# Two-layer sequence model with cross attention, top-k context attention and state-space block

A Trainium2 kernel in Tile, and a series of changes to it. Each change is traced through the code, then its result is given.

`program` keeps the residual stream `c.x` in SBUF and runs layer 0 (`l0_xattn`, `l0_attn`, `l0_ffn`) and then layer 1 (context attention, state-space block, attention, quantised feed-forward), each with its own SBUF and PSUM pools. TensorE matmuls and transposes write PSUM tiles, ScalarE and VectorE move them to SBUF, and DMAs load weights and context and rearrange keys into `kts` and `kt`. In `l1_context` 32 units of (batch, half, head) pass through `scores`, `chosen` and `gathered`, while the generators `keys` and `gathered` are stepped in between so that the next batch's keys and the weighted context overlap the selection. Every read after a write and every reuse of a slot is ordered by semaphores derived from the tiles' accesses. A tag with `bufs=n` has n slots, and a further tile of the tag waits until an earlier one has had all its accesses.

## The inputs

The reference program's inputs, by name, type and shape:

~~~text
x: float32 [4, 256, 256]
ctx_768: float32 [4, 4096, 192]
mask_BxS2_bf1: bool [4, 4096]
mask_BxS_bf1: bool [4, 256]
L0_xattn_Wq: float32 [256, 256]
L0_xattn_Wk: float32 [192, 256]
L0_xattn_Wv: float32 [192, 256]
L0_xattn_Wo: float32 [256, 256]
L0_attn_Wq: float32 [256, 512]
L0_attn_Wk: float32 [256, 512]
L0_attn_Wv: float32 [256, 512]
L0_attn_Wo: float32 [512, 256]
L0_ffn_gate_W: float32 [8, 256]
L0_ffn_gate_b: float32 [8]
L0_ffn_wi_W: float32 [1024, 256]
L0_ffn_wi_b: float32 [1024]
L0_ffn_wo_W: float32 [256, 1024]
L0_ffn_wo_b: float32 [256]
L0_ffn_lora_A: float32 [8, 4, 256]
L0_ffn_lora_B: float32 [8, 1024, 4]
L1_xattn_Wq: float32 [256, 128]
L1_xattn_Wk: float32 [192, 128]
L1_xattn_Wv: float32 [192, 256]
L1_xattn_W_film_in: float32 [256, 512]
L1_xattn_b_film_in: float32 [512]
L1_xattn_W_film_out: float32 [256, 512]
L1_xattn_b_film_out: float32 [512]
L1_xattn_g_norm_in: float32 [256]
L1_xattn_b_norm_in: float32 [256]
L1_xattn_g_norm_out: float32 [256]
L1_xattn_b_norm_out: float32 [256]
L1_xattn_g_ffn: float32 [256]
L1_xattn_b_ffn: float32 [256]
L1_xattn_W1: float32 [256, 1024]
L1_xattn_b1: float32 [1024]
L1_xattn_W2: float32 [1024, 256]
L1_xattn_b2: float32 [256]
L1_xattn_log_dt: float32 [256]
L1_xattn_A_re: float32 [256, 64]
L1_xattn_A_im: float32 [256, 64]
L1_xattn_C_re: float32 [256, 64]
L1_xattn_C_im: float32 [256, 64]
L1_xattn_D_skip: float32 [256]
L1_xattn_mod_gate: float32 []
L1_attn_Wq: float32 [256, 256]
L1_attn_bq: float32 [256]
L1_attn_Wk: float32 [256, 256]
L1_attn_bk: float32 [256]
L1_attn_Wv: float32 [256, 256]
L1_attn_bv: float32 [256]
L1_attn_Wp: float32 [256, 256]
L1_attn_bp: float32 [256]
L1_ffn_weight: float32 [256, 256]
L1_ffn_bias: float32 [256]
L1_ffn_delta_w: float32 [256, 8]
L1_ffn_delta_act: float32 [1]
~~~

## The kernel

This version passes the check below. Parts that the changes do not touch are left out, as marked.

~~~python
import math
from contextlib import ExitStack
from functools import partial
import numpy as np
import concourse.bass as bass
import concourse.tile as tile
from concourse import mybir
from concourse.masks import make_identity
F32 = mybir.dt.float32
BF16 = mybir.dt.bfloat16
I32 = mybir.dt.int32
U32 = mybir.dt.uint32
U8 = mybir.dt.uint8
AF = mybir.ActivationFunctionType
ALU = mybir.AluOpType
AX = mybir.AxisListType
PSUM = bass.MemoryType.PSUM
P = 128
B, S, D = 4, 256, 256
NB = B * 2
G, DC = 4096, 192
GT = G // P
EPS = 1e-5
BIG = float(2.0 ** 100)
GAMMA = 0.99
MAGIC = 1.5 * 2.0 ** 23
TURN = [float(np.float32(2 * np.pi - 6.28125))]
TURN.append(2 * np.pi - 6.28125 - TURN[0])
TAKEN = -3.0e38
class Ctx:
    pass
def load(c, pool, name, shape, dt=F32):
    t = pool.tile(shape, dt, tag=name, name=name)
    c.nc.sync.dma_start(t, c.a[name])
    return t
def load_k(c, pool, name):
    k, n = c.a[name].shape
    t = pool.tile([P, k // P, n], F32, tag=name, name=name)
    c.nc.sync.dma_start(t, c.a[name].rearrange("(k p) n -> p k n", p=P))
    return t
def load_k192(c, pool, name):
    n = c.a[name].shape[1]
    t = pool.tile([P, 2, n], F32, tag=name, name=name)
    c.nc.sync.dma_start(t[:, 0, :], c.a[name][0:P, :])
    c.nc.sync.dma_start(t[0:64, 1, :], c.a[name][P:DC, :])
    return t
def load_bc(c, pool, name):
    n = c.a[name].shape[-1]
    t = pool.tile([P, n], F32, tag=name, name=name)
    c.nc.sync.dma_start(t, c.a[name].partition_broadcast(P))
    return t
def rsqrt(c, pool, var, n):
    nc = c.nc
    v = pool.tile([P, n], F32, tag="rs_v", name="rs_v")
    nc.vector.tensor_scalar(v, var, EPS, None, ALU.add)
    r = pool.tile([P, n], F32, tag="rs_r", name="rs_r")
    nc.scalar.activation(r, v, AF.Sqrt)
    y = pool.tile([P, n], F32, tag="rs_y", name="rs_y")
    nc.vector.reciprocal(y, r)
    t = pool.tile([P, n], F32, tag="rs_t", name="rs_t")
# ... lines 61 to 63 left out
    o = pool.tile([P, n], F32, tag="rs_o", name="rs_o")
    nc.vector.tensor_tensor(o, y, t, ALU.mult)
    return o
def layernorm(c, pool, out, src, n=NB):
    nc = c.nc
    mv = pool.tile([P, n, 2], F32, tag="ln_mv", name="ln_mv")
    for i in range(n):
        st = pool.tile([P, 6], F32, tag="ln_st", name="ln_st")
        nc.vector.bn_stats(st, src[:, i, :])
        nc.vector.bn_aggr(mv[:, i, :], st)
    rs = rsqrt(c, pool, mv[:, :, 1], n)
    for i in range(n):
        nc.vector.tensor_scalar(
            out[:, i, :], src[:, i, :], mv[:, i, 0:1], rs[:, i : i + 1], ALU.subtract, ALU.mult
        )
def to_channels(c, psum, out, src, n=NB, gain=None, bias=None):
    nc = c.nc
    for k in range(2):
        for i0 in range(0, n, 4):
            m = min(4, n - i0)
            ps = psum.tile([P, 512], F32, tag="mm", name="ps_t")
# ... lines 85 to 93 left out
def normed_channels(c, pool, psum):
    xnT = pool.tile([P, 2, B * S], F32, tag="xnT", name="xnT")
    with c.tc.tile_pool(name="norm", bufs=1) as tmp:
        xn = tmp.tile([P, NB, D], F32, tag="xn", name="xn")
        layernorm(c, tmp, xn, c.x)
        to_channels(c, psum, xnT, xn)
    return xnT
def attn_finish(c, pool, psum, o_ps, on):
    nc = c.nc
    o_sb = pool.tile([P, S], F32, tag="o_sb", name="o_sb")
    nc.scalar.copy(o_sb, o_ps)
    den = psum.tile([P, 512], F32, tag="mm", name="den")
    nc.tensor.matmul(den[:, :S], c.sel, o_sb, start=True, stop=True)
    rec = pool.tile([P, S], F32, tag="o_rec", name="o_rec")
    nc.vector.reciprocal(rec, den[:, :S])
    nc.vector.tensor_tensor(on, o_sb, rec, ALU.mult)
def add_projected(c, psum, b, ons, wo, bias=None):
    nc = c.nc
    n = len(ons)
    for tt in range(2):
        ps = psum.tile([P, 512], F32, tag="mm", name="ps_wo")
# ... lines 115 to 120 left out
        if bias is not None:
            nc.gpsimd.tensor_tensor(xi, xi, bias, ALU.add)
def l0_xattn_weights(c, pool):
    w = Ctx()
    w.wk = load_kk(c, pool, "x0_wk", c.nc.scalar)
    w.mu = pool.tile([64, S], U8, tag="mu", name="mu")
    c.nc.sync.dma_start(w.mu, c.a["gmask"].rearrange("b (a k) -> (b a) k", k=S))
    w.wq = load_k(c, pool, "x0_wq")
    w.wv = load_kk(c, pool, "x0_wv")
    w.wo = load_k(c, pool, "x0_wo")
    return w
def mask_rows(c, pool, mu):
    nc = c.nc
    mf = pool.tile([64, S], F32, tag="mf", name="mf")
    nc.vector.tensor_scalar(mf, mu, 1.0, BIG, ALU.subtract, ALU.mult)
    nc.sync.dma_start(c.mrow.rearrange("b (a k) -> (b a) k", k=S), mf)
def context_keys(c, pool, b, c4, queue=None):
    t = pool.tile([P, 1536], F32, tag="ctxT", name="ctxT")
    (queue or c.nc.sync).dma_start(t, c.a["ctxT"][b, c4])
    return t
def load_kk(c, pool, name, queue=None):
    n = c.a[name].shape[1]
    t = pool.tile([P, 2, n], F32, tag=name, name=name)
    queue = queue or c.nc.sync
    queue.dma_start(t[:, 0, :], c.a[name][0:P, :])
    for i in range(2):
        queue.dma_start(t[64 * i : 64 * i + 64, 1, :], c.a[name][P:DC, :])
    return t
def l0_xattn(c, w):
    nc, tc = c.nc, c.tc
    W = 17
    LEAD = 18
    with ExitStack() as es:
        one = es.enter_context(tc.tile_pool(name="x0_one", bufs=1))
        ring = es.enter_context(tc.tile_pool(name="x0_ring", bufs=7, space=PSUM))
        acc = es.enter_context(tc.tile_pool(name="x0_acc", bufs=1, space=PSUM))
        two = es.enter_context(tc.tile_pool(name="x0_two", bufs=2))
        def bank(name):
            return ring.tile([P, 512], F32, tag="mm", name=name)
        kts, vs, mexps = [], [], []
        for i in range(2):
            kt = one.tile([P, 2, G], F32, tag=f"kt{i}", name=f"kt{i}")
            kts.append(kt)
            v = one.tile([P, GT * 8 * W + 16], F32, tag=f"v{i}", name=f"v{i}")
            vs.append(v)
            m = one.tile([P, 2, P], F32, tag=f"mexp{i}", name=f"mexp{i}")
            mexps.append(m)
        for j in range(2):
            nc.gpsimd.memset(kts[0][:, j, :], 1.0)
        def mask(b, gp):
            for i in range(2):
                nc.sync.dma_start(kts[gp][17:P:32, i, :], c.mrow[b].partition_broadcast(4))
        def keys(b, gp):
            gs = slice(gp * P, (gp + 1) * P)
            for c4 in range(4):
                ctxT = context_keys(c, two, b, c4, nc.scalar if (b, gp) == (0, 0) else nc.sync)
                pss = [bank("ps_k0"), bank("ps_k1")]
                for j, ps in enumerate(pss):
                    nc.tensor.matmul(ps, w.wk[:, 0, gs], ctxT[:, j * 512 : (j + 1) * 512], start=True, stop=False)
                for j, ps in enumerate(pss):
                    hs = slice(64 * j, 64 * j + 64)
                    nc.tensor.matmul(ps, w.wk[hs, 1, gs], ctxT[hs, 1024:1536], start=False, stop=True)
                ks = two.tile([P, 2, 512], F32, tag="ks", name="ks")
                for j, ps in enumerate(pss):
                    nc.scalar.copy(ks[:, j, :], ps)
                for i in range(2):
                    for h in range(4):
                        r = 64 * i + 16 * h
                        nc.sync.dma_start(
                            kts[gp][32 * h : 32 * h + 16, i, c4 * 1024 : (c4 + 1) * 1024],
                            ks[r : r + 16].rearrange("p j n -> p (j n)"),
                        )
                yield
        def values(b, gp):
            v = vs[gp]
            gs = slice(gp * P, (gp + 1) * P)
            for c4 in range(4):
                ctxT = context_keys(c, two, b, c4)
                pss = [bank("ps_v0"), bank("ps_v1")]
                for i in range(4):
                    ks = slice(i * P, (i + 1) * P)
                    for j, ps in enumerate(pss):
                        k0 = j * 512 + i * P
                        nc.tensor.matmul(ps[:, ks], ctxT[:, k0 : k0 + P], w.wv[:, 0, gs], start=True, stop=False)
                    for j, ps in enumerate(pss):
                        hs = slice(64 * j, 64 * j + 64)
                        nc.tensor.matmul(
                            ps[:, ks],
                            ctxT[hs, 1024 + i * P : 1024 + (i + 1) * P],
                            w.wv[hs, 1, gs],
                            start=False,
                            stop=True,
                        )
                for j, ps in enumerate(pss):
                    n0 = (8 * c4 + 4 * j) * 8
                    o = v[:, n0 * W : (n0 + 32) * W].rearrange("p (n d) -> p n d", d=W)
                    nc.scalar.copy(o[:, :, 0:16], ps.rearrange("p (n d) -> p n d", d=16))
                yield
        mask_rows(c, one, w.mu)
# ... lines 220 to 225 left out
        for j in range(2):
            nc.vector.memset(kts[1][:, j, :], 1.0)
        qas, qbs, mxs = {}, {}, {}
        def queries(u):
            b, g = divmod(u, 4)
            ps = bank("ps_q")
            for k in range(2):
                nc.tensor.matmul(
                    ps[:, :S],
                    w.wq[:, k, g * P : (g + 1) * P],
                    xnT[:, k, b * S : (b + 1) * S],
                    start=(k == 0),
                    stop=(k == 1),
                )
            q = two.tile([P, S], F32, tag="qa", name="qa")
            nc.vector.tensor_scalar(q, ps[:, :S], 0.25, c.cols[:, 3:4], ALU.mult, ALU.add)
            qas[u] = q
            mxs[u] = two.tile([P, 2, 4, 8], F32, tag="mx", name="mx")
        def with_largest(u):
            mexp = mexps[u % 2]
            nc.vector.tensor_reduce(
                mexp.rearrange("p t (h r) -> p t h r", r=32)[:, :, :, 16], mxs.pop(u), AX.X, ALU.max, negate=True
            )
            ps = bank("ps_m")
            for tt in range(2):
                nc.tensor.transpose(ps[:, tt * P : (tt + 1) * P], mexp[:, tt, :], c.ident)
            qb = two.tile([P, S], F32, tag="qb", name="qb")
            nc.vector.tensor_tensor(qb, ps[:, :S], qas.pop(u), ALU.add)
            qbs[u] = qb
        o_pss, late = {}, []
        def sums(k):
# ... lines 257 to 260 left out
            if n == 0:
                o_pss[u] = acc.tile([P, 512], F32, tag="o", name="o_ps")
# ... lines 263 to 274 left out
        def finish(u):
            b, g = divmod(u, 4)
            on = one.tile([P, S], F32, tag=f"on{g}", name=f"on{g}")
            attn_finish(c, two, ring, o_pss.pop(u)[:, :S], on)
            ons.append(on)
            if g == 3:
                add_projected(c, ring, b, ons, w.wo)
                ons.clear()
        def step(s, a):
            ew = {}
            for hp in range(2):
# ... lines 286 to 292 left out
                def weigh(k):
                    u, kp = s
                    for h, ps in ts.items():
                        hs = slice(32 * h, 32 * h + 32)
                        ks = slice((2 * kp + k) * P, (2 * kp + k + 1) * P)
                        nc.tensor.matmul(
                            ps[:, k * S : (k + 1) * S],
                            kts[u % 4 // 2][hs, u % 2, ks],
                            qbs[u][hs, :],
                            start=True,
                            stop=True,
                        )
# ... lines 305 to 317 left out
                if s:
                    weigh(1)
                    for h, ps in ts.items():
                        e = two.tile([P, 2, S], F32, tag=f"e{h}", name=f"e{h}")
# ... lines 322 to 358 left out
def ctx_channels(c, psum, out, cx):
    nc = c.nc
    ps = psum.tile([P, 512], F32, tag="mm", name="ps_c0")
    for i in range(4):
        nc.tensor.transpose(ps[:, i * P : (i + 1) * P], cx[:, i, 0:P], c.ident)
    nc.vector.tensor_copy(out[:, 0, :], ps)
    ps = psum.tile([P, 512], F32, tag="mm", name="ps_c1")
    for i in range(4):
        nc.tensor.transpose(ps[0:64, i * P : (i + 1) * P], cx[:, i, P:DC], c.ident)
    nc.scalar.copy(out[0:64, 1, :], ps[0:64, :])
def with_maxima(c, psum, mexp, qz, qz2):
    nc = c.nc
    ps = psum.tile([P, 512], F32, tag="mm", name="ps_m")
    for tt in range(2):
        nc.tensor.transpose(ps[:, tt * P : (tt + 1) * P], mexp[:, tt, :], c.ident)
    for h in range(4):
        hs = slice(32 * h, 32 * h + 32)
        nc.vector.tensor_tensor(qz2[hs, h, :], ps[hs, :S], qz[hs, h, :], ALU.add)
def l0_attn_weights(c, pool):
    w = Ctx()
    w.wq = load_k(c, pool, "a0_wq")
    w.wk = load_k(c, pool, "a0_wk")
    w.wv = load_k(c, pool, "a0_wv")
    w.wo = load_k(c, pool, "a0_wo")
    w.decay = load(c, pool, "decay", [P, 2, S])
    return w
def l0_attn(c, w, beside):
    nc, tc = c.nc, c.tc
    with ExitStack() as es:
        one = es.enter_context(tc.tile_pool(name="a0_one", bufs=1))
        big = es.enter_context(tc.tile_pool(name="a0_big", bufs=3, space=PSUM))
        psum = es.enter_context(tc.tile_pool(name="a0_ps", bufs=3, space=PSUM))
        acc = es.enter_context(tc.tile_pool(name="a0_acc", bufs=2, space=PSUM))
        xnT = normed_channels(c, one, psum)
        two = es.enter_context(tc.tile_pool(name="a0_two", bufs=2))
        zs = []
        for i in range(2):
            z = one.tile([P, 3, 4, S], F32, tag=f"z{i}", name=f"z{i}")
            nc.gpsimd.memset(z, 0.0)
            zs.append(z)
        def masked_scores(lhs, rhs, which, name):
            s0 = two.tile([P, 4, S], F32, tag=name + "0", name=name + "0")
            s1 = two.tile([P, 4, P], F32, tag=name + "1", name=name + "1")
            for hp in range(2):
                ps = big.tile([P, 2, S], F32, tag="big", name="ps_s0")
# ... lines 404 to 406 left out
            ps = big.tile([P, 4, P], F32, tag="big", name="ps_s1")
# ... lines 408 to 411 left out
        for b in range(B):
            kn = two.tile([P, 2, 512], F32, tag="kn", name="kn")
            vn = two.tile([P, 2, 512], F32, tag="vn", name="vn")
            for wt, dst in ((w.wk, kn), (w.wv, vn)):
                for tt in range(2):
                    ps = psum.tile([P, 512], F32, tag="mm", name="ps_n")
# ... lines 418 to 427 left out
            for g in range(4):
# ... lines 429 to 432 left out
                for i, wt in enumerate((w.wq, w.wk)):
                    ps = psum.tile([P, 512], F32, tag="mm", name="ps_qk")
# ... lines 435 to 442 left out
                    t = two.tile([P, S], F32, tag=f"qk{i}", name=f"qk{i}")
# ... lines 444 to 451 left out
                ps = acc.tile([P, 512], F32, tag="acc", name="ps_w")
# ... lines 453 to 459 left out
                ps = psum.tile([P, 512], F32, tag="mm", name="ps_u")
# ... lines 461 to 466 left out
                nu = two.tile([P, 2, P], F32, tag="nu", name="nu")
                nc.scalar.mul(nu, ps[:, 0:S].rearrange("p (t c) -> p t c", t=2), -1.0)
                z0, z1 = masked_scores(qt, z[:, 2, :, :], 0, "z")
                ps = acc.tile([P, 512], F32, tag="acc", name="ps_o")
                for h in range(4):
                    hs, hc = slice(32 * h, 32 * h + 32), slice(g * P + 32 * h, g * P + 32 * h + 32)
                    nc.tensor.matmul(ps[hs, 0:S], vn[:, 0, hc], z0[:, h, :], start=True, stop=False)
                    nc.tensor.matmul(ps[hs, 0:S], nu[:, 0, hs], p0[:, h, :], start=False, stop=False)
                    nc.tensor.matmul(ps[hs, P:S], vn[:, 1, hc], z1[:, h, :], start=False, stop=False)
                    nc.tensor.matmul(ps[hs, P:S], nu[:, 1, hs], p1[:, h, :], start=False, stop=True)
                oT = two.tile([P, S], F32, tag=f"oT{g}", name=f"oT{g}")
                nc.scalar.copy(oT, ps[:, 0:S])
# ... lines 479 to 482 left out
def l0_ffn_weights(c, pool):
    w = Ctx()
    w.ga = load_k(c, pool, "f0_ga")
    w.wi = load_k(c, pool, "f0_wi")
    w.wo = load_k(c, pool, "f0_wo")
    w.lb = load(c, pool, "f0_lb", [32, 1024])
    w.bi = load(c, pool, "f0_bi", [P, 8])
    w.bg = load_bc(c, pool, "f0_bg")
    w.bo = load_bc(c, pool, "f0_bo")
    w.iota = load_bc(c, pool, "iota8")
    return w
def l0_ffn(c, w):
    nc, tc = c.nc, c.tc
    with ExitStack() as es:
        one = es.enter_context(tc.tile_pool(name="f0_one", bufs=1))
        psum = es.enter_context(tc.tile_pool(name="f0_ps", bufs=6, space=PSUM))
        xnT = normed_channels(c, one, psum)
        two = es.enter_context(tc.tile_pool(name="f0_two", bufs=2))
        ps = psum.tile([P, NB, 40], F32, tag="mm", name="ps_g")
# ... lines 502 to 506 left out
        logits = one.tile([P, NB, 8], F32, tag="logits", name="logits")
        nc.vector.tensor_tensor(logits, ps[:, :, 0:8], w.bg.unsqueeze(1).to_broadcast([P, NB, 8]), ALU.add)
        low = one.tile([P, NB, 32], F32, tag="low", name="low")
        nc.scalar.copy(low, ps[:, :, 8:40])
        top = one.tile([P, NB, 8], F32, tag="top", name="top")
        idx = one.tile([P, NB, 8], U32, tag="idx", name="idx")
# ... lines 513 to 515 left out
        first = one.tile([P, NB], F32, tag="first", name="first")
        nc.vector.tensor_copy(first, idx[:, :, 0])
        hot = one.tile([P, NB, 8], F32, tag="hot", name="hot")
# ... lines 519 to 524 left out
        kept = one.tile([P, NB, 32], F32, tag="kept", name="kept")
# ... lines 526 to 531 left out
        keptT = one.tile([32, B * S], F32, tag="keptT", name="keptT")
        for half in range(2):
            ps = psum.tile([P, 512], F32, tag="mm", name="ps_kt")
# ... lines 535 to 537 left out
        for half in range(2):
            ts = slice(half * 512, (half + 1) * 512)
            hT = two.tile([P, 8, 512], F32, tag="hT", name="hT")
            for j in range(8):
                fs = slice(j * P, (j + 1) * P)
                ps = psum.tile([P, 512], F32, tag="mm", name="ps_h")
# ... lines 544 to 547 left out
            for i in range(4):
                ps = psum.tile([P, 512], F32, tag="mm", name="ps_o")
# ... lines 550 to 556 left out
def poly(nc, out, x, coefs):
    nc.vector.tensor_scalar(out, x, coefs[-1], None, ALU.mult)
    for k in coefs[-2::-1]:
        nc.vector.scalar_tensor_tensor(out, out, k, x, ALU.add, ALU.mult)
def nearest(nc, out, x, scale):
    nc.vector.tensor_scalar(out, x, scale, MAGIC, ALU.mult, ALU.add)
    nc.vector.tensor_scalar(out, out, MAGIC, None, ALU.subtract)
def exp_less(c, pool, x, less, shape, tag):
    nc = c.nc
    t = {n: pool.tile(shape, F32, tag=f"{tag}_{n}", name=f"{tag}_{n}") for n in ("x", "k", "r", "p", "o")}
# ... lines 567 to 571 left out
    bits = pool.tile(shape, I32, tag=f"{tag}_b", name=f"{tag}_b")
# ... lines 573 to 577 left out
def cmul(nc, out, a, b, tmp):
    (o0, o1), (a0, a1), (b0, b1) = out, a, b
    nc.vector.tensor_tensor(o0, a0, b0, ALU.mult)
    nc.vector.tensor_tensor(tmp, a1, b1, ALU.mult)
    nc.vector.tensor_tensor(o0, o0, tmp, ALU.subtract)
    nc.vector.tensor_tensor(o1, a0, b1, ALU.mult)
    nc.vector.tensor_tensor(tmp, a1, b0, ALU.mult)
    nc.vector.tensor_tensor(o1, o1, tmp, ALU.add)
def s4d_kernel(c, pool):
# ... lines 587 to 589 left out
    def new(name, shape=n2):
        return pool.tile(shape, F32, tag="s4_" + name, name="s4_" + name)
    def pair(name):
        t = pool.tile([P, 2, 2, 64], F32, tag="s4_" + name, name="s4_" + name)
        return t[:, 0, :, :], t[:, 1, :, :]
# ... lines 595 to 669 left out
def l1_context_weights(c, pool):
    w = Ctx()
    w.wq = load_k(c, pool, "x1_wq2")
    w.wk = load_kk(c, pool, "x1_wku")
    w.keep = load(c, pool, "x1_keep", [P, NB], dt=U8)
    return w
def l1_context(c, w):
    nc, tc = c.nc, c.tc
    units = [(b, tt, h) for b in range(B) for tt in range(2) for h in range(4)]
    bad = c.keep.tile([1, 1], I32, tag="bad", name="bad")
    with ExitStack() as es:
        one = es.enter_context(tc.tile_pool(name="x1_one", bufs=1))
        big = es.enter_context(tc.tile_pool(name="x1_big", bufs=2, space=PSUM))
        psum = es.enter_context(tc.tile_pool(name="x1_ps", bufs=1, space=PSUM))
        pst = es.enter_context(tc.tile_pool(name="x1_pt", bufs=2, space=PSUM))
        acc = es.enter_context(tc.tile_pool(name="x1_acc", bufs=1, space=PSUM))
        keep = one.tile([P, NB], F32, tag="keep", name="keep")
        nc.vector.tensor_copy(keep, w.keep)
        xT = one.tile([P, 2, B * S], F32, tag="xT", name="xT")
        with tc.tile_pool(name="x1_xt", bufs=1) as tmp:
            xt = tmp.tile([P, NB, D], F32, tag="xt", name="xt")
            layernorm(c, tmp, xt, c.x)
            nc.sync.dma_start(c.xt, xt)
            to_channels(c, psum, xT, xt)
        two = es.enter_context(tc.tile_pool(name="x1_two", bufs=2))
        four = es.enter_context(tc.tile_pool(name="x1_four", bufs=4))
        scs = es.enter_context(tc.tile_pool(name="x1_sc", bufs=8))
        ews = es.enter_context(tc.tile_pool(name="x1_e", bufs=16))
        kt = one.tile([P, 4, G // 2], F32, tag="kt", name="kt")
        for h in range(4):
            for r in (32, 96):
                nc.gpsimd.memset(kt[r : r + 32, h, :], 0.0)
        counts = one.tile([P, len(units), 4], F32, tag="counts", name="counts")
        def keys(b):
            for half in range(2):
                r = 64 * half + 32
                mrow = c.mrow[b : b + 1, half * (G // 2) : (half + 1) * (G // 2)]
                nc.sync.dma_start(kt[r : r + 1, :, :], mrow.unsqueeze(1).to_broadcast([1, 4, G // 2]))
            for c4 in range(4):
                ctxT = context_keys(c, two, b, c4)
                half, k0 = divmod(c4 * 1024, G // 2)
                for j in range(2):
                    hs = slice(64 * j, 64 * j + 64)
                    ps = psum.tile([P, 512], F32, tag="mm", name="ps_k")
                    nc.tensor.matmul(ps, w.wk[:, 0, :], ctxT[:, j * 512 : (j + 1) * 512], start=True, stop=False)
                    nc.tensor.matmul(ps, w.wk[hs, 1, :], ctxT[hs, 1024:1536], start=False, stop=True)
                    ks = two.tile([P, 512], F32, tag="ks", name="ks")
                    nc.scalar.copy(ks, ps)
                    for h in range(4):
                        nc.sync.dma_start(
                            kt[64 * half : 64 * half + 32, h, k0 + j * 512 : k0 + (j + 1) * 512],
                            ks[32 * h : 32 * h + 32, :],
                        )
                yield
        def queries(b):
            q = one.tile([P, 4, S], F32, tag="q", name="q")
            for h in range(4):
                ps = psum.tile([P, 512], F32, tag="mm", name="ps_q")
                for k in range(2):
                    nc.tensor.matmul(
                        ps[:, :S],
                        w.wq[:, k, h * P : (h + 1) * P],
                        xT[:, k, b * S : (b + 1) * S],
                        start=(k == 0),
                        stop=(k == 1),
                    )
                nc.vector.tensor_scalar(q[:, h, :], ps[:, :S], 32.0 ** -0.5, c.cols[:, 6:7], ALU.mult, ALU.add)
            return q
        qs, cxs = {}, {}
        def load_ctx(b):
            cxs[b] = []
            for c4 in range(4):
                t = four.tile([P, 8, DC], F32, tag="cx", name="cx")
                nc.sync.dma_start(
                    t, c.a["ctx"][b, c4 * 1024 : (c4 + 1) * 1024, :].rearrange("(n p) c -> p n c", p=P)
                )
                cxs[b].append(t)
        def scores(u):
            b, tt, h = units[u]
            sc = []
            for c4 in range(4):
                ps = big.tile([P, 2, 512], F32, tag="big", name="ps_s")
                for half in range(2):
                    hs = slice(64 * half, 64 * half + 64)
                    nc.tensor.matmul(
                        ps[:, half, :],
                        qs[b][hs, h, tt * P : (tt + 1) * P],
                        kt[hs, h, c4 * 512 : (c4 + 1) * 512],
                        start=True,
                        stop=True,
                    )
                t = scs.tile([P, 2, 512], F32, tag="sc", name="sc")
                nc.scalar.copy(t, ps)
                sc.append(t)
            return sc
        def chosen(u, sc):
            b, tt, h = units[u]
            cand = two.tile([P, 32, 8], F32, tag="cand", name="cand")
            for n in range(32):
                c4, i = divmod(n, 8)
                nc.vector.max(cand[:, n, :], sc[c4][:, i // 4, (i % 4) * P : (i % 4 + 1) * P])
            top = two.tile([P, 32], F32, tag="top", name="top")
            flat = cand.rearrange("p n k -> p (n k)")
# ... lines 773 to 777 left out
            neg = two.tile([P, 2], F32, tag="neg", name="neg")
            nc.vector.tensor_scalar(neg, top[:, 0:32:31], -1.0, None, ALU.mult)
            e = []
            for c4 in range(4):
                t = ews.tile([P, 2, 512], F32, tag="e", name="e")
# ... lines 783 to 785 left out
            e32 = two.tile([P, 32], F32, tag="e32", name="e32")
# ... lines 787 to 791 left out
            r = two.tile([P, 1], F32, tag="r", name="r")
# ... lines 793 to 795 left out
            diag = two.tile([P, P], F32, tag=f"diag{h}", name=f"diag{h}")
            nc.gpsimd.tensor_scalar(diag, c.ident, r, None, ALU.mult)
            return e, diag
        def gathered(b, tt, es):
            ps_c = acc.tile([P, 512], F32, tag="acc", name="ps_c")
            n = 0
            for c4 in range(4):
                for half in range(2):
                    ps = pst.tile([P, 512], F32, tag="pt", name="ps_w")
# ... lines 805 to 813 left out
                    wT = two.tile([P, 512], F32, tag="wT", name="wT")
                    nc.scalar.copy(wT, ps)
                    for i in range(4):
                        t, j = divmod(half * 16 + c4 * 4 + i, 8)
                        nc.tensor.matmul(
                            ps_c[:, :DC], wT[:, i * P : (i + 1) * P], cxs[b][t][:, j, :], start=(n == 0), stop=(n == 31)
                        )
                        n += 1
                yield
            o = two.tile([P, DC], F32, tag="o", name="o")
            nc.scalar.copy(o, ps_c[:, :DC])
            nc.sync.dma_start(c.cn[:, 2 * b + tt, :], o)
        for _ in keys(0):
            pass
        qs[0] = queries(0)
        load_ctx(0)
        sc = {0: scores(0), 1: scores(1)}
        group, late, more = [], iter(()), iter(())
        for u, (b, tt, h) in enumerate(units):
            group.append(chosen(u, sc.pop(u)))
            if u + 2 < len(units):
                if (u + 2) % 8 == 0:
                    for _ in more:
                        pass
                    qs[(u + 2) // 8] = queries((u + 2) // 8)
                sc[u + 2] = scores(u + 2)
            if u % 8 == 5 and b + 1 < B:
                more = keys(b + 1)
            for _ in range(4):
# ... lines 843 to 853 left out
        sums = one.tile([P, len(units)], F32, tag="sums", name="sums")
        nc.vector.tensor_reduce(sums, counts, AX.X, ALU.add)
        most = one.tile([P, 1], F32, tag="most", name="most")
        nc.vector.tensor_reduce(most, sums, AX.X, ALU.max)
        ps = psum.tile([P, 512], F32, tag="mm", name="ps_b")
        nc.tensor.transpose(ps[0:1, 0:P], most, c.ident)
        worst = one.tile([1, 1], F32, tag="worst", name="worst")
# ... lines 861 to 866 left out
def l1_context_general(c):
    nc, tc = c.nc, c.tc
    w = Ctx()
    with ExitStack() as es:
        one = es.enter_context(tc.tile_pool(name="x1_one", bufs=1))
        big = es.enter_context(tc.tile_pool(name="x1_big", bufs=2, space=PSUM))
        psum = es.enter_context(tc.tile_pool(name="x1_ps", bufs=2, space=PSUM))
        acc = es.enter_context(tc.tile_pool(name="x1_acc", bufs=2, space=PSUM))
# ... lines 875 to 877 left out
        out = one.tile([P, NB, DC], F32, tag="cn", name="cn")
        xT = one.tile([P, 2, B * S], F32, tag="xT", name="xT")
        with tc.tile_pool(name="xg_xt", bufs=1) as tmp:
            xt = tmp.tile([P, NB, D], F32, tag="xt", name="xt")
            nc.sync.dma_start(xt, c.xt)
            to_channels(c, psum, xT, xt)
        two = es.enter_context(tc.tile_pool(name="x1_two", bufs=2))
        keep = one.tile([P, NB], F32, tag="keep", name="keep")
        nc.vector.tensor_copy(keep, w.keep)
        qzs = []
        for i in range(2):
            q = one.tile([P, 4, S], F32, tag=f"qz{i}", name=f"qz{i}")
# ... lines 890 to 894 left out
        def load_ctx(b):
            cx = two.tile([P, GT, DC], F32, tag="cx", name="cx")
            for ch in range(8):
                nc.sync.dma_start(
                    cx[:, ch * 4 : (ch + 1) * 4, :],
                    c.a["ctx"][b, ch * 512 : (ch + 1) * 512, :].rearrange("(n p) c -> p n c", p=P),
                )
            return cx
        def keys_queries(b, cx):
            kts = [one.tile([P, G], F32, tag=f"kt{g}", name=f"kt{g}") for g in range(2)]
            for ch in range(8):
                cs = slice(ch * 512, (ch + 1) * 512)
                mu = two.tile([P, 512], U8, tag="mu", name="mu")
                nc.sync.dma_start(mu, c.a["gmask"][b, cs].partition_broadcast(P))
                mb = two.tile([P, 512], F32, tag="mb", name="mb")
                nc.vector.tensor_scalar(mb, mu, 1.0, c.cols[:, 4:5], ALU.subtract, ALU.mult)
                ctxT = two.tile([P, 2, 512], F32, tag="ctxT", name="ctxT")
                ctx_channels(c, psum, ctxT, cx[:, ch * 4 : (ch + 1) * 4, :])
                for g in range(2):
                    gs = slice(g * P, (g + 1) * P)
                    ps = psum.tile([P, 512], F32, tag="mm", name="ps_k")
# ... lines 916 to 918 left out
            for g in range(2):
                ps = psum.tile([P, 512], F32, tag="mm", name="ps_q")
# ... lines 921 to 934 left out
        def scores(u):
            b, tt, h = units[u]
            if (tt, h) == (0, 0):
                kts[b] = keys_queries(b, cxs[b])
            if (tt, h) == (0, 1) and b + 1 < B:
                cxs[b + 1] = load_ctx(b + 1)
            sc = two.tile([P, G], F32, tag="sc", name="sc")
            for c2 in range(4):
                ps = big.tile([P, 2, 512], F32, tag="big", name="ps_s")
                for j in range(2):
                    ch = 2 * c2 + j
                    nc.tensor.matmul(
                        ps[:, j, :],
                        qzs[b % 2][:, h, tt * P : (tt + 1) * P],
                        kts[b][h // 2][:, ch * 512 : (ch + 1) * 512],
                        start=True,
                        stop=True,
                    )
                nc.scalar.copy(sc[:, c2 * 1024 : (c2 + 1) * 1024], ps)
            return sc
        def chosen(u, sc):
            b, tt, h = units[u]
            top = two.tile([P, 32], F32, tag="top", name="top")
            wk = two.tile([P, G], F32, tag="wk", name="wk")
            neg = two.tile([P, 1], F32, tag="neg", name="neg")
# ... lines 960 to 968 left out
            e32 = two.tile([P, 32], F32, tag="e32", name="e32")
            nc.scalar.activation(e32, top, AF.Exp, bias=neg)
            nc.vector.scalar_tensor_tensor(wk, wk, TAKEN, sc, ALU.is_equal, ALU.mult)
            r = two.tile([P, 1], F32, tag="r", name="r")
# ... lines 973 to 976 left out
        def gathered(u, wk, r):
            b, tt, h = units[u]
            ps_c = acc.tile([P, 512], F32, tag="acc", name="ps_c")
            for n0 in range(0, GT, 4):
                ps = psum.tile([P, 512], F32, tag="mm", name="ps_w")
                for i in range(4):
                    nc.tensor.transpose(ps[:, i * P : (i + 1) * P], wk[:, (n0 + i) * P : (n0 + i + 1) * P], c.ident)
                wT = two.tile([P, 512], F32, tag="wT", name="wT")
# ... lines 985 to 1025 left out
def l1_ssm(c, w):
    nc, tc = c.nc, c.tc
    with ExitStack() as es:
        one = es.enter_context(tc.tile_pool(name="s1_one", bufs=1))
        two = es.enter_context(tc.tile_pool(name="s1_two", bufs=2))
        psum = es.enter_context(tc.tile_pool(name="s1_ps", bufs=8, space=PSUM))
        xt = one.tile([P, NB, D], F32, tag="xt", name="xt")
        nc.sync.dma_start(xt, c.xt)
        cn = one.tile([P, NB, DC], F32, tag="cn", name="cn")
        nc.sync.dma_start(cn, c.cn)
        kern = one.tile([P, 2, S], F32, tag="kern", name="kern")
        nc.sync.dma_start(kern, c.kern)
        cnT = one.tile([P, 2, B * S], F32, tag="cnT", name="cnT")
        for i0 in range(0, NB, 4):
            ctx_channels(c, psum, cnT[:, :, i0 * P : (i0 + 4) * P], cn[:, i0 : i0 + 4, :])
        vT = one.tile([P, 2, B * S], F32, tag="vT", name="vT")
        for k in range(2):
            ks = slice(k * P, (k + 1) * P)
            for half in range(2):
                ts = slice(half * 512, (half + 1) * 512)
                ps = psum.tile([P, 512], F32, tag="mm", name="ps_v")
# ... lines 1047 to 1052 left out
        def film(j, i):
            ps = psum.tile([P, 512], F32, tag="mm", name="ps_f")
            for k in range(2):
                nc.tensor.matmul(
                    ps, vT[:, k, i * P : (i + 1) * P], w.film[j][:, k, :], start=(k == 0), stop=(k == 1)
                )
            f = two.tile([P, 512], F32, tag="film", name="film")
            nc.vector.tensor_tensor(f, ps, w.filmb[j], ALU.add)
            return f[:, 0:D], f[:, D : 2 * D]
        xi = one.tile([P, NB, D], F32, tag="xi", name="xi")
# ... lines 1063 to 1070 left out
        kT = one.tile([P, 2, D], F32, tag="kT", name="kT")
        for l in range(2):
            ps = psum.tile([P, 512], F32, tag="mm", name="ps_kt")
# ... lines 1074 to 1076 left out
        kh = one.tile([P, 2, 2, D], F32, tag="kh", name="kh")
        for f in range(2):
            ps = psum.tile([P, 2, D], F32, tag="mm", name="ps_kh")
# ... lines 1080 to 1085 left out
        yh = one.tile([P, 2, 2, B, D], F32, tag="yh", name="yh")
        for f in range(2):
            for b in range(0, B, 2):
                pss = []
                for s in range(2):
                    ps = psum.tile([P, 2, D], F32, tag="mm", name="ps_xh")
# ... lines 1092 to 1098 left out
                for s, (k0, k1, op) in enumerate(((kc, ks, ALU.subtract), (ks, kc, ALU.add))):
                    y = yh[:, f, s, b : b + 2, :]
                    t = two.tile([P, 2, D], F32, tag="yt", name="yt")
# ... lines 1102 to 1104 left out
        for b in range(0, B, 2):
            for l in range(2):
                ps = psum.tile([P, 2, D], F32, tag="mm", name="ps_y")
# ... lines 1108 to 1125 left out
        for half in range(2):
            ts = slice(half * 512, (half + 1) * 512)
            gT = two.tile([P, 8, 512], F32, tag="gT", name="gT")
            for j in range(8):
                ps = psum.tile([P, 512], F32, tag="mm", name="ps_h")
# ... lines 1131 to 1135 left out
            for n in range(4):
                i = half * 4 + n
                ps = psum.tile([P, 512], F32, tag="mm", name="ps_o")
# ... lines 1139 to 1150 left out
def l1_attn_weights(c, pool):
    w = Ctx()
    w.qk = [load_k(c, pool, n) for n in ("a1_wq", "a1_wqs", "a1_wk", "a1_wks")]
    w.qkb = load(c, pool, "a1_qkb", [P, 4, 4])
    w.wv = load_k(c, pool, "a1_wv")
    w.bv = load_bc(c, pool, "a1_bv")
    w.wp = load_k(c, pool, "a1_wp")
    w.bp = load_bc(c, pool, "a1_bp")
    w.rope = load(c, pool, "rope", [P, 2, S])
    w.causal = load(c, pool, "causal", [P, 3, P])
    return w
def l1_attn(c, w):
    nc, tc = c.nc, c.tc
    with ExitStack() as es:
        one = es.enter_context(tc.tile_pool(name="a1_one", bufs=1))
        big = es.enter_context(tc.tile_pool(name="a1_big", bufs=3, space=PSUM))
        psum = es.enter_context(tc.tile_pool(name="a1_ps", bufs=3, space=PSUM))
        acc = es.enter_context(tc.tile_pool(name="a1_acc", bufs=2, space=PSUM))
        xnT = normed_channels(c, one, psum)
        two = es.enter_context(tc.tile_pool(name="a1_two", bufs=2))
        nc.vector.tensor_scalar(w.qkb[:, 2, :], w.qkb[:, 2, :], c.cols[:, 5:6], None, ALU.add)
        qzs, mexps, vs = [], [], []
        for i in range(2):
            q = one.tile([P, 2, 4, S], F32, tag=f"qz{i}", name=f"qz{i}")
            nc.gpsimd.memset(q, 0.0)
            qzs.append(q)
            m = one.tile([P, 2, P], F32, tag=f"mexp{i}", name=f"mexp{i}")
            nc.gpsimd.memset(m, 0.0)
            mexps.append(m)
            v = one.tile([P, 2, 16, 32], F32, tag=f"v{i}", name=f"v{i}")
            nc.gpsimd.memset(v[:, :, :, 16:32], 1.0)
            vs.append(v)
        def values(b):
            for tt in range(2):
                ps = psum.tile([P, 512], F32, tag="mm", name="ps_v")
                for k in range(2):
                    nc.tensor.matmul(
                        ps[:, :D],
                        xnT[:, k, b * S + tt * P : b * S + (tt + 1) * P],
                        w.wv[:, k, :],
                        start=(k == 0),
                        stop=(k == 1),
                    )
                nc.vector.tensor_tensor(
                    vs[b % 2][:, tt, :, 0:16],
                    ps[:, :D].rearrange("p (h d) -> p h d", d=16),
                    w.bv.rearrange("p (h d) -> p h d", d=16),
                    ALU.add,
                )
        def rotated(b, g, which):
            terms = []
            for r in range(2):
                n = 2 * which + r
                ps = psum.tile([P, 512], F32, tag="mm", name="ps_qk")
# ... lines 1205 to 1212 left out
                t = two.tile([P, S], F32, tag=f"rot{r}", name=f"rot{r}")
# ... lines 1214 to 1216 left out
        def scored(u):
# ... lines 1218 to 1221 left out
            kt = two.tile([P, S], F32, tag="kt", name="kt")
# ... lines 1223 to 1228 left out
            for tt, heads in ((0, 4), (1, 2)):
                n = (tt + 1) * P
                for h0 in range(0, 4, heads):
                    ps = big.tile([P, heads, n], F32, tag="big", name="ps_n")
# ... lines 1233 to 1236 left out
                    m = two.tile([P, heads, n], F32, tag=f"msk{tt}", name=f"msk{tt}")
# ... lines 1238 to 1242 left out
        def weighted(u, kt):
# ... lines 1244 to 1246 left out
            e0 = two.tile([P, 4, S], F32, tag="e0", name="e0")
            for hp in range(0, 4, 2):
                ps = big.tile([P, 2, S], F32, tag="big", name="ps_s0")
# ... lines 1250 to 1252 left out
            e1 = two.tile([P, 4, P], F32, tag="e1", name="e1")
            ps = big.tile([P, 4, P], F32, tag="big", name="ps_s1")
# ... lines 1255 to 1257 left out
            o_ps = acc.tile([P, 512], F32, tag="acc", name="o_ps")
# ... lines 1259 to 1263 left out
            on = two.tile([P, S], F32, tag=f"on{g}", name=f"on{g}")
# ... lines 1265 to 1275 left out
def l1_ffn_weights(c, pool):
    w = Ctx()
    w.w = load_k(c, pool, "f1_w")
    w.b = load_bc(c, pool, "f1_b")
    w.delta = pool.tile([P, 17], F32, tag="delta", name="delta")
    c.nc.sync.dma_start(
        w.delta[:, 0:16].rearrange("p (j n) -> p j n", j=2), c.a["f1_dw"].rearrange("(j p) n -> p j n", p=P)
    )
    c.nc.sync.dma_start(w.delta[:, 16:17], c.a["f1_da"].partition_broadcast(P))
    return w
def two_to_half_tanh(c, pool, delta, shape):
    v = c.nc.vector
    z = pool.tile(shape, F32, tag="tz", name="tz")
    v.tensor_scalar(z, delta, 8.0, None, ALU.mult)
    em = exp_less(c, pool, z, 1.0, shape, "th")
    v.tensor_scalar(z, em, 2.0, None, ALU.add)
    v.reciprocal(z, z)
    v.tensor_tensor(z, z, em, ALU.mult)
    v.tensor_scalar(z, z, float(0.5 * np.log(2.0)), None, ALU.mult)
    return exp_less(c, pool, z, 0.0, shape, "t2")
def mxfp4(c, pool, x, n, factor):
    v = c.nc.vector
    shape = [P, n, 32]
    scale = pool.tile([P, n], F32, tag="mx_s", name="mx_s")
    inv = pool.tile([P, n], F32, tag="mx_i", name="mx_i")
    t = pool.tile(shape, F32, tag="mx_t", name="mx_t")
# ... lines 1302 to 1314 left out
def l1_ffn(c, w, out):
    nc, tc = c.nc, c.tc
    with ExitStack() as es:
        one = es.enter_context(tc.tile_pool(name="f1_one", bufs=1))
        psum = es.enter_context(tc.tile_pool(name="f1_ps", bufs=4, space=PSUM))
        factor = two_to_half_tanh(c, one, w.delta, [P, 17])
        mxfp4(c, one, w.w.rearrange("p j (n k) -> p (j n) k", k=32), 16, factor[:, 0:16])
        wT = one.tile([P, 2, D], F32, tag="wT", name="wT")
        to_channels(c, psum, wT, w.w, n=2)
        xn = one.tile([P, NB, D], F32, tag="xn", name="xn")
        layernorm(c, one, xn, c.x)
        xnT = one.tile([P, 2, B * S], F32, tag="xnT", name="xnT")
# ... lines 1327 to 1332 left out
        for i in range(NB):
            x = c.x[:, i, :]
            nc.gpsimd.tensor_tensor(x, x, w.b, ALU.add)
            ps = psum.tile([P, 512], F32, tag="mm", name="ps_o")
# ... lines 1337 to 1340 left out
            nc.vector.tensor_tensor(x, ps[:, :D], x, ALU.add)
            nc.sync.dma_start(out[:, i, :], x)
def program(tc, a, out):
    nc = tc.nc
    c = Ctx()
    c.nc, c.tc, c.a = nc, tc, a
    with ExitStack() as es:
        const = es.enter_context(tc.tile_pool(name="const", bufs=1))
        c.x = const.tile([P, NB, D], F32, tag="x", name="x")
        xv = a["x"].rearrange("b (t p) d -> p (b t) d", p=P)
        for i in range(0, NB, 2):
            nc.sync.dma_start(c.x[:, i : i + 2, :], xv[:, i : i + 2, :])
        c.ident = const.tile([P, P], F32, tag="ident", name="ident")
        make_identity(nc, c.ident)
        c.cols = load(c, const, "cols", [P, 8])
        c.sel = load(c, const, "sel", [P, P])
        dram = es.enter_context(tc.tile_pool(name="dram", bufs=1, space=bass.MemoryType.DRAM))
        c.mrow = dram.tile([B, G], F32, tag="mrow", name="mrow")
        c.kern = dram.tile([P, 2, S], F32, tag="kern", name="kern")
        c.xt = dram.tile([P, NB, D], F32, tag="xt", name="xt")
        c.cn = dram.tile([P, NB, DC], F32, tag="cn", name="cn")
        with tc.tile_pool(name="w_a0", bufs=1) as pool_a0:
            with tc.tile_pool(name="w_x0", bufs=1, side="right") as pool:
                w = l0_xattn_weights(c, pool)
                l0_xattn(c, w)
                w_a0 = l0_attn_weights(c, pool_a0)
            pool_f0 = es.enter_context(ExitStack())
            w_f0 = l0_ffn_weights(c, pool_f0.enter_context(tc.tile_pool(name="w_f0", bufs=1, side="right")))
            with tc.tile_pool(name="s4", bufs=1, side="right") as pool:
                l0_attn(c, w_a0, s4d_kernel(c, pool))
        with tc.tile_pool(name="x1_keep", bufs=1) as keep:
            c.keep = keep
            with tc.tile_pool(name="w_x1", bufs=1) as pool:
# ... lines 1374 to 1377 left out
            right = es.enter_context(tc.tile_pool(name="w_a1", bufs=1, side="right"))
            with tc.tile_pool(name="w_s1", bufs=1) as pool:
# ... lines 1380 to 1384 left out
def _pad_cols(w, heads, width, to):
    k = w.shape[0]
    o = np.zeros((k, heads, to), np.float32)
    o[:, :, :width] = w.reshape(k, heads, width)
    return o.reshape(k, heads * to)
# ... lines 1390 to 1491 left out
def kernel(**inputs):
# ... lines 1493 to 1496 left out
    a = {
        k[3:]: nc.dram_tensor(k, v.shape, mybir.dt.from_np(v.dtype), kind="ExternalInput").ap()
        for k, v in arrays.items()
    }
    out = nc.dram_tensor("out", (B, S, D), F32, kind="ExternalOutput").ap()
# ... lines 1502 to 1506 left out
~~~

## The check

Each version is built for the chip and then run in the instruction-level simulator with its race detector on. The run must end, and the outputs must be finite and agree with the reference within bounds. A version can fail by a data race (a PSUM bank conflict among them), a semaphore race, a deadlock, NaN or inf, wrong values, a read of memory that it has not written, or a refusal by the build. The simulator fills memory that was never written with NaN and refuses most reads of bytes that still belong to an earlier tile. Tile gives a tile its slot at its first write; tiles of one tag take their slots in the order in which the code first writes them, while other ready work may be reordered; a deadlock over slots is found when the kernel is built.

## Change 1, to the kernel above

~~~diff
--- before.py
+++ after.py
@@ -122,15 +122,15 @@
             nc.gpsimd.tensor_tensor(xi, xi, bias, ALU.add)
 def l0_xattn_weights(c, pool):
     w = Ctx()
-    w.wk = load_kk(c, pool, "x0_wk", c.nc.scalar)
-    w.mu = pool.tile([64, S], U8, tag="mu", name="mu")
-    c.nc.sync.dma_start(w.mu, c.a["gmask"].rearrange("b (a k) -> (b a) k", k=S))
     w.wq = load_k(c, pool, "x0_wq")
+    w.wk = load_kk(c, pool, "x0_wk")
     w.wv = load_kk(c, pool, "x0_wv")
     w.wo = load_k(c, pool, "x0_wo")
     return w
-def mask_rows(c, pool, mu):
+def mask_rows(c, pool):
     nc = c.nc
+    mu = pool.tile([64, S], U8, tag="mu", name="mu")
+    nc.sync.dma_start(mu, c.a["gmask"].rearrange("b (a k) -> (b a) k", k=S))
     mf = pool.tile([64, S], F32, tag="mf", name="mf")
     nc.vector.tensor_scalar(mf, mu, 1.0, BIG, ALU.subtract, ALU.mult)
     nc.sync.dma_start(c.mrow.rearrange("b (a k) -> (b a) k", k=S), mf)
@@ -173,7 +173,7 @@
         def keys(b, gp):
             gs = slice(gp * P, (gp + 1) * P)
             for c4 in range(4):
-                ctxT = context_keys(c, two, b, c4, nc.scalar if (b, gp) == (0, 0) else nc.sync)
+                ctxT = context_keys(c, two, b, c4)
                 pss = [bank("ps_k0"), bank("ps_k1")]
                 for j, ps in enumerate(pss):
                     nc.tensor.matmul(ps, w.wk[:, 0, gs], ctxT[:, j * 512 : (j + 1) * 512], start=True, stop=False)
@@ -216,7 +216,7 @@
                     o = v[:, n0 * W : (n0 + 32) * W].rearrange("p (n d) -> p n d", d=W)
                     nc.scalar.copy(o[:, :, 0:16], ps.rearrange("p (n d) -> p n d", d=16))
                 yield
-        mask_rows(c, one, w.mu)
+        mask_rows(c, one)
         mask(0, 0)
         xnT = normed_channels(c, one, ring)
         for v, m in zip(vs, mexps):
~~~

The change moves the loads of `x0_wk` and the first `ctxT` chunks from the scalar queue to `nc.sync`, reorders the weight loads, and allocates and loads `mu` inside `mask_rows`. Two things are to be checked: whether `mu` and `mf` fit in `x0_one` beside its other tiles, and whether `c.mrow` is fully written before `mask` reads it into `kts`.

`mu` is `[64, S]` in `U8`, 256 bytes per partition; `mf` is `[64, S]` in `F32`, 1024 bytes, and was in `x0_one` already. Only the 256 bytes of `mu` move, out of `w_x0` and into `x0_one`. Both pools are open for the whole of `l0_xattn`. The printed tiles of `x0_one` come to 116096 bytes instead of 115840, `w_x0` shrinks by the same 256, and the sum stays as it was. `mask_rows` is called once, so one slot per tag is enough.

`mask_rows` loads `mu`, VectorE turns it into `mf`, and one store writes 64 rows of 256 values, which is all 4 × 4096 of `c.mrow`. `mask(0, 0)` follows in the code and reads `c.mrow[b]`. `c.mrow` is a tile of the pool `dram`, so this read is recorded as depending on the store and waits for its completion semaphore; the shared sync queue is not what orders them. The matmuls wait in the same way for `x0_wk` and `ctxT`, whichever queue loads them.

Verdict: it passes the check.

Result: the version passed the check.

## Change 2, on top of change 1

~~~diff
--- before.py
+++ after.py
@@ -138,13 +138,12 @@
     t = pool.tile([P, 1536], F32, tag="ctxT", name="ctxT")
     (queue or c.nc.sync).dma_start(t, c.a["ctxT"][b, c4])
     return t
-def load_kk(c, pool, name, queue=None):
+def load_kk(c, pool, name):
     n = c.a[name].shape[1]
     t = pool.tile([P, 2, n], F32, tag=name, name=name)
-    queue = queue or c.nc.sync
-    queue.dma_start(t[:, 0, :], c.a[name][0:P, :])
+    c.nc.sync.dma_start(t[:, 0, :], c.a[name][0:P, :])
     for i in range(2):
-        queue.dma_start(t[64 * i : 64 * i + 64, 1, :], c.a[name][P:DC, :])
+        c.nc.sync.dma_start(t[64 * i : 64 * i + 64, 1, :], c.a[name][P:DC, :])
     return t
 def l0_xattn(c, w):
     nc, tc = c.nc, c.tc
@@ -750,7 +749,7 @@
             for c4 in range(4):
                 ps = big.tile([P, 2, 512], F32, tag="big", name="ps_s")
                 for half in range(2):
-                    hs = slice(64 * half, 64 * half + 64)
+                    hs = slice(64 * half, 64 * half + 33)
                     nc.tensor.matmul(
                         ps[:, half, :],
                         qs[b][hs, h, tt * P : (tt + 1) * P],
~~~

The change drops the `queue` argument of `load_kk` and shortens the partition slice `hs` in `scores` of `l1_context` from 64 rows to 33. Two things are to be checked: whether every remaining call of `load_kk` passes no queue, and whether the rows of `kt` and `qs[b]` outside the new `hs` add nothing to the scores.

The printed calls are `load_kk(c, pool, "x0_wk")`, `load_kk(c, pool, "x0_wv")` and `load_kk(c, pool, "x1_wku")`. In the version it starts from, each passes three arguments, so the default `c.nc.sync` was already the queue in use. The body still issues the same three copies: 128 rows into plane 0 and the last 64 rows into both halves of plane 1.

In `l1_context` the memsets write 0.0 to rows 32 to 63 and 96 to 127 of `kt`. `keys` then writes the mask to rows 32 and 96, and the copies from `ks` to rows 0 to 31 and 64 to 95. Rows 33 to 63 and 97 to 127 have no other writer and stay zero. The new `hs` covers rows 0 to 32 and 64 to 96, that is, 32 key rows and the mask row of each half. Each of the 31 dropped rows contributed a finite `q` value times 0.0. Both operands still start at partition 0 or 64, so the scores are unchanged.

Verdict: it passes the check.

Result: the version passed the check.

## Change 3, to the kernel above

~~~diff
--- before.py
+++ after.py
@@ -495,7 +495,7 @@
     nc, tc = c.nc, c.tc
     with ExitStack() as es:
         one = es.enter_context(tc.tile_pool(name="f0_one", bufs=1))
-        psum = es.enter_context(tc.tile_pool(name="f0_ps", bufs=6, space=PSUM))
+        psum = es.enter_context(tc.tile_pool(name="f0_ps", bufs=4, space=PSUM))
         xnT = normed_channels(c, one, psum)
         two = es.enter_context(tc.tile_pool(name="f0_two", bufs=2))
         ps = psum.tile([P, NB, 40], F32, tag="mm", name="ps_g")
~~~

The change lowers the buffer count of the PSUM pool `f0_ps` in `l0_ffn` from six to four. Two things are to be checked: whether the code never needs more than four tiles of tag `mm` live at once, and whether each `mm` tile, `ps_g` included, has had its last read before a later tile takes its slot.

Every printed request for tag `mm` in this pool binds one local name, `ps`: `ps_t` in `to_channels`, then `ps_g`, `ps_kt`, `ps_h` and `ps_o`. The counts in code order are 4, 1 and 2, and then 8 and 4 in each `half`, 31 in all. Each tile is one bank at most: `ps_g` has 8 × 40 × 4 = 1280 bytes, the `[P, 512]` tiles 2048. No printed list keeps a tile, and the next request rebinds the name, so the code needs one `mm` tile at a time. Four slots exceed that; the extra ones only let matmuls run ahead.

A slot passes on when all accesses of its tile are done, and the next tile's first write waits for that. `ps_g` is the fifth tile and follows the four `ps_t`. It is read by the `logits` addition and by `nc.scalar.copy(low, ps[:, :, 8:40])`. Their other operand is only `w.bg`, loaded in `l0_ffn_weights`, so neither needs a later `mm` tile. The slot is released, and its next owner writes after both reads.

Verdict: it passes the check.

Result: the version passed the check.

## Change 4, on top of change 2

~~~diff
--- before.py
+++ after.py
@@ -183,12 +183,10 @@
                 for j, ps in enumerate(pss):
                     nc.scalar.copy(ks[:, j, :], ps)
                 for i in range(2):
-                    for h in range(4):
-                        r = 64 * i + 16 * h
-                        nc.sync.dma_start(
-                            kts[gp][32 * h : 32 * h + 16, i, c4 * 1024 : (c4 + 1) * 1024],
-                            ks[r : r + 16].rearrange("p j n -> p (j n)"),
-                        )
+                    nc.sync.dma_start(
+                        kts[gp].rearrange("(h r) i n -> h r i n", r=32)[:, 0:16, i, c4 * 1024 : (c4 + 1) * 1024],
+                        ks[64 * i : 64 * i + 64].rearrange("(h r) j n -> h r (j n)", r=16),
+                    )
                 yield
         def values(b, gp):
             v = vs[gp]
@@ -706,19 +704,20 @@
                 nc.sync.dma_start(kt[r : r + 1, :, :], mrow.unsqueeze(1).to_broadcast([1, 4, G // 2]))
             for c4 in range(4):
                 ctxT = context_keys(c, two, b, c4)
+                pss = [pst.tile([P, 512], F32, tag="pt", name=f"ps_k{j}") for j in range(2)]
+                for j, ps in enumerate(pss):
+                    nc.tensor.matmul(ps, w.wk[:, 0, :], ctxT[:, j * 512 : (j + 1) * 512], start=True, stop=False)
+                for j, ps in enumerate(pss):
+                    hs = slice(64 * j, 64 * j + 64)
+                    nc.tensor.matmul(ps, w.wk[hs, 1, :], ctxT[hs, 1024:1536], start=False, stop=True)
                 half, k0 = divmod(c4 * 1024, G // 2)
-                for j in range(2):
-                    hs = slice(64 * j, 64 * j + 64)
-                    ps = psum.tile([P, 512], F32, tag="mm", name="ps_k")
-                    nc.tensor.matmul(ps, w.wk[:, 0, :], ctxT[:, j * 512 : (j + 1) * 512], start=True, stop=False)
-                    nc.tensor.matmul(ps, w.wk[hs, 1, :], ctxT[hs, 1024:1536], start=False, stop=True)
+                for j, ps in enumerate(pss):
                     ks = two.tile([P, 512], F32, tag="ks", name="ks")
                     nc.scalar.copy(ks, ps)
-                    for h in range(4):
-                        nc.sync.dma_start(
-                            kt[64 * half : 64 * half + 32, h, k0 + j * 512 : k0 + (j + 1) * 512],
-                            ks[32 * h : 32 * h + 32, :],
-                        )
+                    nc.sync.dma_start(
+                        kt.rearrange("(a r) h n -> a h r n", r=64)[half, :, 0:32, k0 + j * 512 : k0 + (j + 1) * 512],
+                        ks.rearrange("(h r) n -> h r n", r=32),
+                    )
                 yield
         def queries(b):
             q = one.tile([P, 4, S], F32, tag="q", name="q")
@@ -749,7 +748,7 @@
             for c4 in range(4):
                 ps = big.tile([P, 2, 512], F32, tag="big", name="ps_s")
                 for half in range(2):
-                    hs = slice(64 * half, 64 * half + 33)
+                    hs = slice(64 * half, 64 * half + 64)
                     nc.tensor.matmul(
                         ps[:, half, :],
                         qs[b][hs, h, tt * P : (tt + 1) * P],
~~~

The change merges per-head key copies into single rearranged DMAs in both `keys` functions, moves `l1_context`'s key matmuls to `pst` tiles, and widens `hs` in `scores` to 64 rows. Two things are to be checked: whether the rearranged patterns on `kts`, `kt` and `ks` reach the same partitions as the per-head copies, and whether `keys` and `gathered` can share `pst`'s two slots.

The per-head slices had the partition as leading dimension. The new views, such as `kt.rearrange("(a r) h n -> a h r n", r=64)`, name the same rows but put `r`, a one-partition step, behind `h`. The Trainium skill's DMA page says that the chip takes the partition from dim 0 only, so these copies mis-address there. Slots are settled at the build, and the second place fails first.

At `u = 5` the code writes `scores(7)`, the eight `pt` tiles of `keys(1)`, then the second step of batch 0's first `gathered`, which `next(late, None)` first steps at `u = 4`. Units 0 to 3 filled 16 `e` slots; the first step freed four for unit 4, so unit 5's `e` needs the second.

Units 5 and 6 hold all eight `sc` slots. `scores(7)` stops with two uncopied `ps_s`, before reading `kt` columns from 1024. Chunk 1 of `keys(1)` must overwrite those, so its two `ks` stay held. Chunk 2 then keeps both `pt` slots, and chunk 3 and the second step's `ps_w` wait behind it. The circle is closed.

Verdict: it deadlocks.

Result: the version deadlocked.

~~~text
DeadlockException: Deadlock detected!
Tile cx_16141 (needed by I-16142, InstDMACopy from kernel.py::741) is waiting for a slot of tag 'cx' (without tag= or offset=, a tile's tag is its name) of pool 'x1_four' (bufs=4); all of that tag's slots are held by cx_14598, cx_14600, cx_14602, cx_14604.
Tile ps_q_15391 (needed by I-15392, InstMatmult from kernel.py::727) is waiting for a slot of tag 'mm' of pool 'x1_ps' (bufs=1); all of that tag's slots are held by ps_q_15387.
Tile q_15386 (needed by I-15390, InstTensorScalarPtr from kernel.py::734) is waiting for a slot of tag 'q' (without tag= or offset=, a tile's tag is its name) of pool 'x1_one' (bufs=1); all of that tag's slots are held by q_14581.
[cut]
~~~

## Change 5, on top of change 2

~~~diff
--- before.py
+++ after.py
@@ -695,9 +695,6 @@
         scs = es.enter_context(tc.tile_pool(name="x1_sc", bufs=8))
         ews = es.enter_context(tc.tile_pool(name="x1_e", bufs=16))
         kt = one.tile([P, 4, G // 2], F32, tag="kt", name="kt")
-        for h in range(4):
-            for r in (32, 96):
-                nc.gpsimd.memset(kt[r : r + 32, h, :], 0.0)
         counts = one.tile([P, len(units), 4], F32, tag="counts", name="counts")
         def keys(b):
             for half in range(2):
@@ -749,7 +746,7 @@
             for c4 in range(4):
                 ps = big.tile([P, 2, 512], F32, tag="big", name="ps_s")
                 for half in range(2):
-                    hs = slice(64 * half, 64 * half + 33)
+                    hs = slice(64 * half, 64 * half + 64)
                     nc.tensor.matmul(
                         ps[:, half, :],
                         qs[b][hs, h, tt * P : (tt + 1) * P],
~~~

The change removes the `nc.gpsimd.memset` calls on `kt` in `l1_context` and widens `hs` in `scores` from 33 rows to 64. Two things are to be checked: whether every row of `kt` that `scores` reads through `hs` has been written before, and whether the rows of `qs[b]` past the mask row make the added products zero.

With the memsets gone, `kt` is written only in `keys`. The mask copy to `kt[r : r + 1, :, :]`, with `r = 64 * half + 32`, fills rows 32 and 96. The copies from `ks` fill rows 0 to 31 and 64 to 95. `hs` now spans rows 0 to 63 and 64 to 127, so rows 33 to 63 and 97 to 127, 62 of 128, are read without any writer. `x1_one` opens over SBUF that closed layer-0 pools used, so such bytes still belong to earlier tiles. The first matmul of `scores(0)`, after `keys(0)`, takes in rows 33 to 63 of `kt`, and the simulator refuses that read.

`queries` writes all 128 rows of `q` from `w.wq` and `c.cols[:, 6:7]`. Zeros there would not help: a matmul reads its whole `kt` operand whatever the other one holds, and zero times a NaN is NaN. The refusal is the simulator's; leftover bytes in the products are sure to be harmless only if they are finite and the `q` rows are zero.

Verdict: it reads memory that it has not written, or goes out of bounds.

Result: the version read memory that it had not written, or went out of bounds.

~~~text
RuntimeError: Attempt to read data for sbuf tensor kt_14705 (id: 1535) accessed memory that's potentially conflicting with
  - logits_14384 (line 506, 
~~~

## Change 6, to the kernel above

~~~diff
--- before.py
+++ after.py
@@ -707,19 +707,20 @@
                 nc.sync.dma_start(kt[r : r + 1, :, :], mrow.unsqueeze(1).to_broadcast([1, 4, G // 2]))
             for c4 in range(4):
                 ctxT = context_keys(c, two, b, c4)
+                pss = [pst.tile([P, 512], F32, tag="pt", name=f"ps_k{j}") for j in range(2)]
+                for j, ps in enumerate(pss):
+                    nc.tensor.matmul(ps, w.wk[:, 0, :], ctxT[:, j * 512 : (j + 1) * 512], start=True, stop=False)
+                for j, ps in enumerate(pss):
+                    hs = slice(64 * j, 64 * j + 64)
+                    nc.tensor.matmul(ps, w.wk[hs, 1, :], ctxT[hs, 1024:1536], start=False, stop=True)
                 half, k0 = divmod(c4 * 1024, G // 2)
-                for j in range(2):
-                    hs = slice(64 * j, 64 * j + 64)
-                    ps = psum.tile([P, 512], F32, tag="mm", name="ps_k")
-                    nc.tensor.matmul(ps, w.wk[:, 0, :], ctxT[:, j * 512 : (j + 1) * 512], start=True, stop=False)
-                    nc.tensor.matmul(ps, w.wk[hs, 1, :], ctxT[hs, 1024:1536], start=False, stop=True)
+                for j, ps in enumerate(pss):
                     ks = two.tile([P, 512], F32, tag="ks", name="ks")
                     nc.scalar.copy(ks, ps)
-                    for h in range(4):
-                        nc.sync.dma_start(
-                            kt[64 * half : 64 * half + 32, h, k0 + j * 512 : k0 + (j + 1) * 512],
-                            ks[32 * h : 32 * h + 32, :],
-                        )
+                    nc.sync.dma_start(
+                        kt.rearrange("(a r) h n -> a h r n", r=64)[half, :, 0:32, k0 + j * 512 : k0 + (j + 1) * 512],
+                        ks.rearrange("(h r) n -> h r n", r=32),
+                    )
                 yield
         def queries(b):
             q = one.tile([P, 4, S], F32, tag="q", name="q")
~~~

The change gives `keys` in `l1_context` two `pst` tiles for its paired matmuls and replaces the four per-head copies from `ks` to `kt` with one rearranged DMA. Two things are to be checked: whether the two `pt` slots can serve both `keys` and `gathered` without a deadlock, and whether the rearranged patterns of `kt` and `ks` address the same partitions as the per-head slices.

Tiles of tag `pt` are first written in code order. At `u = 5` that order is `scores(7)` without any, eight from the four chunks of `keys(1)`, then `ps_w` for the second step of batch 0's first `gathered`; `next(late, None)` first steps it at `u = 4`.

Units 0 to 3 take all 16 `e` slots and the first step frees four, which unit 4 takes. Unit 5's `e` thus needs the second step. Until then units 5 and 6 fill the eight `sc` slots, `scores(7)` cannot empty its first two `ps_s`, and its matmuls on `kt` columns 1024 to 2047 cannot start. Chunk 1 of `keys(1)` writes those columns, so its DMAs wait with both `ks` slots. Chunk 2's `ps_k0` and `ps_k1` stay uncopied in both `pt` slots. Chunk 3 waits, and `ps_w` behind it: a deadlock.

The views put `r`, a partition step, behind `h`. By the Trainium skill's DMA page only dim 0 selects partitions, so a chip would mis-address these copies. The build stops before any copy runs.

Verdict: it deadlocks.

Result: the version deadlocked.

~~~text
DeadlockException: Deadlock detected!
Tile cx_16333 (needed by I-16334, InstDMACopy from kernel.py::744) is waiting for a slot of tag 'cx' (without tag= or offset=, a tile's tag is its name) of pool 'x1_four' (bufs=4); all of that tag's slots are held by cx_14790, cx_14792, cx_14794, cx_14796.
Tile ps_q_15583 (needed by I-15584, InstMatmult from kernel.py::730) is waiting for a slot of tag 'mm' of pool 'x1_ps' (bufs=1); all of that tag's slots are held by ps_q_15579.
Tile q_15578 (needed by I-15582, InstTensorScalarPtr from kernel.py::737) is waiting for a slot of tag 'q' (without tag= or offset=, a tile's tag is its name) of pool 'x1_one' (bufs=1); all of that tag's slots are held by q_14773.
[cut]
~~~

## Change 7, on top of change 2

~~~diff
--- before.py
+++ after.py
@@ -749,7 +749,7 @@
             for c4 in range(4):
                 ps = big.tile([P, 2, 512], F32, tag="big", name="ps_s")
                 for half in range(2):
-                    hs = slice(64 * half, 64 * half + 33)
+                    hs = slice(64 * half, 64 * half + 64)
                     nc.tensor.matmul(
                         ps[:, half, :],
                         qs[b][hs, h, tt * P : (tt + 1) * P],
@@ -838,6 +838,7 @@
                 sc[u + 2] = scores(u + 2)
             if u % 8 == 5 and b + 1 < B:
                 more = keys(b + 1)
+                qs[b + 1] = queries(b + 1)
             for _ in range(4):
                 next(more, None)
             next(late, None)
@@ -1361,8 +1362,8 @@
         with tc.tile_pool(name="w_a0", bufs=1) as pool_a0:
             with tc.tile_pool(name="w_x0", bufs=1, side="right") as pool:
                 w = l0_xattn_weights(c, pool)
+                w_a0 = l0_attn_weights(c, pool_a0)
                 l0_xattn(c, w)
-                w_a0 = l0_attn_weights(c, pool_a0)
             pool_f0 = es.enter_context(ExitStack())
             w_f0 = l0_ffn_weights(c, pool_f0.enter_context(tc.tile_pool(name="w_f0", bufs=1, side="right")))
             with tc.tile_pool(name="s4", bufs=1, side="right") as pool:
~~~

The change widens `hs` in `scores` to 64 rows, adds a `queries(b + 1)` call where `keys(b + 1)` is created, and loads the `l0_attn` weights before `l0_xattn`. Two things are to be checked: whether the single `q` slot has no reader of `qs[b]` left when the added call writes it, and whether the `w_a0` tiles fit in SBUF beside `l0_xattn`'s pools.

`q` has one slot, and `scores` alone reads `qs[b]`. Units 0 to 7 are batch 0. At `u = 5`, `sc[u + 2] = scores(u + 2)` emits `scores(7)`, the batch's last reader, before the added call, so the new `q` is written only after that read. `scores(7)` waits on `sc` slots, which `chosen` frees once it has `e` slots, and `gathered` frees those through `pt` and `acc`, never `mm`; a `ps_q` held in the single `mm` slot closes no circle. At `u = 6` the queries are computed again. The first copy has no reader, is free after its four writes, and held equal values.

The `w_a0` tiles are three 256 × 512 matrices and one of 512 × 256, each of 4096 bytes per partition, and `decay` of 2048, 18432 in all. Beside them the printed tiles of `x0_one` take 116096, `x0_two` 45568, `w_x0` 12288, `const` 9248 and `norm` 8440. The sum is 210072, under the about 208 KiB that the Trainium skill's SBUF page gives as usable.

The wider `hs` adds rows of `kt` that the memsets set to 0.0.

Verdict: it passes the check.

Result: the version passed the check.
